# A change to a kernel

A Trainium2 kernel in Tile for eight cores. Each change is traced through the code before it is run; then its result is given, and at the end why.

## The inputs

From the reference program:

~~~python
kernel_name = 'mk_macaron_d1_jaxref_r8_d9d753'
~~~

The reference program's inputs, by name, type and shape, before any split over the cores:

~~~text
L0_attn_x: bfloat16 [32, 256, 128]
L0_attn_Wq: bfloat16 [128, 128]
L0_attn_Wk: bfloat16 [128, 128]
L0_attn_Wv: bfloat16 [128, 128]
L0_attn_Wo: bfloat16 [128, 128]
L0_attn_bo: bfloat16 [128]
L0_ffn_ln1_g: bfloat16 [128]
L0_ffn_ln1_b: bfloat16 [128]
L0_ffn_Wqkv: bfloat16 [128, 384]
L0_ffn_Wproj: bfloat16 [128, 128]
L0_ffn_ln2_g: bfloat16 [128]
L0_ffn_ln2_b: bfloat16 [128]
L0_ffn_Wgate: bfloat16 [128, 8]
L0_ffn_W1: bfloat16 [8, 128, 512]
L0_ffn_b1: bfloat16 [8, 512]
L0_ffn_W2: bfloat16 [8, 512, 128]
L0_ffn_b2: bfloat16 [8, 128]
~~~

## The kernel

This version passes the check below. Parts that the changes do not touch are left out, as marked.

~~~python
import math
import ml_dtypes
import numpy as np
import concourse.bass as bass
from concourse import mybir
from concourse.kernels.custom_comms.mesh import tile_mesh_allgather_device
dt = mybir.dt
AF = mybir.ActivationFunctionType
ALU = mybir.AluOpType
AX = mybir.AxisListType
F32, F16, BF16 = dt.float32, dt.float16, dt.bfloat16
GROUP = [list(range(8))]
EPS = 1e-5
CAPACITY = 2048.0
def input_shard_spec():
    return {}
def _f32_consts():
    p = np.arange(128)
    f = (p % 64) // 8 % 4
    inv = (1.0 / 10000.0 ** (np.arange(0, 8, 2, dtype=np.float32) / np.float32(8.0))).astype(np.float32)
    ang = np.arange(256, dtype=np.float32)[None, :] * inv[f][:, None]
    cos, sin = np.cos(ang), np.sin(ang)
    sc = np.float32(1.0 / math.sqrt(8.0))
    expw = np.tile(8.0 - np.arange(8, dtype=np.float32), (128, 1))
    return np.concatenate([cos * sc, sin * sc, cos, sin, expw], axis=1).astype(np.float32)
def _bf16_consts():
    p = np.arange(128)
    ident = np.eye(128)
    tri = (p[:, None] <= p[None, :]).astype(np.float64)
    ones = np.ones((128, 128))
    return np.concatenate([ident, tri, ones], axis=1).astype(ml_dtypes.bfloat16)
BIG = 60000.0
def _f16_consts():
    sel = np.zeros((128, 4, 2, 64))
    for hp in range(2):
        sel[48 + hp, :, hp, :] = 1.0
    r = np.arange(64)
    sel[64:, :, :] = BIG * np.eye(64)[:, None, None, :]
    tq = np.zeros((128, 64))
    tk = np.zeros((128, 64))
    tq[64:] = -BIG * (r[None, :] < r[:, None])
    tk[64:] = -BIG * (r[None, :] > r[:, None])
    return np.concatenate([sel.reshape(128, 512), tq, tk], axis=1).astype(np.float16)
class Event:
    t = None
class Proc:
    def __init__(self, prio, gen, t, last):
        self.prio, self.gen, self.t, self.last, self.req = prio, gen, t, last, None
class Order:
    HOP, TABLE, BIAS = 0.2, 1.3, 0.15
    def __init__(self, tokens):
        self.free = {"pe": 0.0, "act": 0.0, "dve": 0.0, "pool": 0.0, "sp": 0.0}
        self.tokens = {k: [(0.0, f"{k}{i}") for i in range(n)] for k, n in tokens.items()}
        self.procs, self.cur, self.table = [], None, None
    def spawn(self, prio, gen):
        c = self.cur
        p = Proc(prio, gen, c.t if c else 0.0, c.last if c else None)
        self.procs.append(p)
        self.step(p, None)
    def step(self, p, value):
        keep, self.cur = self.cur, p
        try:
            p.req = p.gen.send(value)
        except StopIteration:
            self.procs.remove(p)
        self.cur = keep
    def delay(self, d):
        self.cur.t += d
    def fire(self, ev):
        ev.t = self.cur.t
    def put(self, token):
        self.tokens[token.rstrip("0123456789")].append((self.cur.t, token))
    def run(self):
        while self.procs:
            moved = True
            while moved:
                moved = False
                for p in list(self.procs):
                    if isinstance(p.req, Event) and p.req.t is not None:
                        p.t = max(p.t, p.req.t)
                        p.req = None
                        self.step(p, None)
                        moved = True
            best = None
            for p in self.procs:
                if p.req is None or isinstance(p.req, Event):
                    continue
                fastest = None
                for opt in p.req if isinstance(p.req, list) else (p.req,):
                    eng, d, tok, table = (opt + (None, None))[:4]
                    start = max(p.t + (0.0 if p.last == eng else self.HOP), self.free[eng])
                    if tok:
                        if not self.tokens[tok]:
                            continue
                        start = max(start, min(self.tokens[tok])[0] + self.HOP)
                    end = start + d + (self.BIAS if eng == "dve" else 0.0)
                    if fastest is None or end < fastest[0]:
                        fastest = (end, start, eng, d, tok, table)
                if fastest and (best is None or (fastest[1], p.prio) < best[0]):
                    best = ((fastest[1], p.prio), p) + fastest[2:]
            if best is None:
                assert not self.procs, [(p.prio, p.gen.__name__) for p in self.procs]
                return
            (start, _), p, eng, d, tok, table = best
            if table and table != self.table:
                self.table = table
                d += self.TABLE
            got = eng
            if tok:
                got = min(self.tokens[tok])
                self.tokens[tok].remove(got)
                got = got[1]
# ... lines 113 to 115 left out
def kernel(tc, ins, outs):
    nc = tc.nc
    V, S, G, T = nc.vector, nc.scalar, nc.gpsimd, nc.tensor
    out = outs[0]
    PS = bass.MemoryType.PSUM
    cf_d = nc.inline_tensor(_f32_consts(), name="cf32")
    cb_d = nc.inline_tensor(_bf16_consts(), name="cbf16")
    rk_d = nc.inline_tensor(
        np.repeat((np.arange(8)[None, :] < np.arange(8)[:, None]).astype(np.float32), 8, axis=1), name="rkmask"
    )
    ch_d = nc.inline_tensor(_f16_consts(), name="cf16")
    with (
        tc.manual_schedule(engines={mybir.EngineType.PE, mybir.EngineType.Activation, mybir.EngineType.DVE, mybir.EngineType.Pool}),
        tc.tile_pool(name="const", bufs=1) as cp,
        tc.tile_pool(name="state", bufs=1) as sp,
        tc.tile_pool(name="work", bufs=1) as wp,
        tc.tile_pool(name="small", bufs=2) as mp,
        tc.tile_pool(name="psum", bufs=1, space=PS) as psp,
    ):
        cb = cp.tile([128, 128 * 3], BF16, name="cb")
        nc.scalar.dma_start(out=cb[:], in_=cb_d[:, :])
        xin = [cp.tile([128, 4, 128], BF16, name=f"xin{j}") for j in range(2)]
        pid = nc.sync.partition_id()
        def load_x(j):
            xd = ins["L0_attn_x"][bass.ds(pid * 2 + 16 * j, 2), :, :].rearrange("b (q p) d -> p (b q) d", p=128)
            nc.sync.dma_start(out=xin[j][:], in_=xd)
        load_x(0)
        rows = cp.tile([36, 128], BF16, name="rows")
        for i, k in enumerate(["L0_ffn_ln1_g", "L0_ffn_ln1_b", "L0_ffn_ln2_g", "L0_ffn_ln2_b"]):
            nc.sync.dma_start(out=rows[32 + i : 33 + i, :], in_=ins[k][:].rearrange("(o d) -> o d", o=1))
        nc.sync.dma_start(out=rows[0:32, :], in_=ins["L0_ffn_b1"][:, :].rearrange("e (c f) -> (e c) f", f=128))
        wqkv = cp.tile([128, 384], BF16, name="wqkv")
        nc.scalar.dma_start(out=wqkv[:], in_=ins["L0_ffn_Wqkv"][:, :])
        ch = cp.tile([128, 640], F16, name="ch")
        nc.scalar.dma_start(out=ch[:], in_=ch_d[:, :])
        cf = cp.tile([128, 1024 + 8], F32, name="cf")
        nc.scalar.dma_start(out=cf[:], in_=cf_d[:, :])
        load_x(1)
        wproj = cp.tile([128, 128], BF16, name="wproj")
        nc.sync.dma_start(out=wproj[:], in_=ins["L0_ffn_Wproj"][:, :])
        wg = cp.tile([128, 8], BF16, name="wg")
        nc.sync.dma_start(out=wg[:], in_=ins["L0_ffn_Wgate"][:, :])
        bo = cp.tile([1, 128], BF16, name="bo")
        wa = cp.tile([128, 4, 128], BF16, name="wa")
        b2 = cp.tile([32, 4, 128], BF16, name="b2")
        rkm = cp.tile([128, 64], F32, name="rkm")
        w1 = cp.tile([128, 8, 512], BF16, name="w1")
        w2 = cp.tile([128, 8, 4, 128], BF16, name="w2")
        def load_rest():
            for e in range(0, 8, 2):
# ... lines 166 to 172 left out
                )
            yield ("pool", 0.5)
            G.memset(b2[:], 0.0)
            yield ("sp", 3.0)
            for t in range(4):
                nc.sync.dma_start(out=b2[8 * t : 8 * t + 8, t, :], in_=ins["L0_ffn_b2"][:, :])
            nc.sync.dma_start(out=rkm[:], in_=rk_d[bass.ds(pid, 1), :].to_broadcast([128, 64]))
            yield ("sp", 2.5)
            for i, k in enumerate(["L0_attn_Wq", "L0_attn_Wk", "L0_attn_Wv", "L0_attn_Wo"]):
                nc.sync.dma_start(out=wa[:, i, :], in_=ins[k][:, :])
            nc.sync.dma_start(out=bo[:], in_=ins["L0_attn_bo"][:].rearrange("(o d) -> o d", o=1))
            O.delay(2.0)
            yield ("pool", 1.5)
            for j in range(2):
                for hp in range(2):
                    G.tensor_copy(
                        perm(wap[:, j, :])[:, hp, :, :],
                        wa[:, j, :].rearrange("p (c h i) -> p h i c", h=2, i=8)[:, hp, :, :],
                    )
        tabs = (cf[:, 0:512], cf[:, 512:1024])
# ... lines 193 to 196 left out
        qd = [cp.tile([128, 2, 8, 256], F16, name=f"qd{j}") for j in range(3)]
        kz = [cp.tile([128, 8, 4, 2, 64], F16, name=f"kz{j}") for j in range(3)]
        kd = [cp.tile([128, 2, 8, 256], F16, name=f"kd{j}") for j in range(3)]
        qz = [cp.tile([128, 8, 4, 2, 64], F16, name=f"qz{j}") for j in range(3)]
        zsel = ch[:, 0:512].rearrange("p (o c) -> p o c", o=1).to_broadcast([128, 8, 512])
        def clear_copy(d):
            G.memset(d[:, 1, :, :].rearrange("p a t -> p (a t)").bitcast(F32), 0.0)
        def set_mask(eng, d, c0):
            m = ch[:, c0 : c0 + 64].rearrange("p (o c) -> p o c", o=1).to_broadcast([128, 32, 64])
            eng(d[:, 0, :, :].rearrange("p a (b t) -> p (a b) t", t=64), m)
        def set_select(eng, d):
            eng(d[:].rearrange("p a b h t -> p (a b h t)").rearrange("p (u c) -> p u c", c=512), zsel)
        nhalf = cp.tile([128, 8], F32, name="nhalf")
        V.memset(nhalf[:], -0.5)
        euler = cp.tile([128, 32], F32, name="euler")
        V.memset(euler[:], math.e)
        for d in (kd[0], kd[1]):
            clear_copy(d)
        id16 = cp.tile([128, 128], F16, name="id16")
        V.tensor_copy(id16[:], idb)
        id32 = cp.tile([128, 128], F32, name="id32")
        V.tensor_copy(id32[:], idb)
        scr = [nc.dram_tensor(f"scr{i}", [2, 2, 3, 8, 8, 256], F16) for i in range(12)]
        mscr = [nc.dram_tensor(f"mscr{i}", [2, 8, 4, 64], F16) for i in range(12)]
        vz = [cp.tile([128, 2, 4, 8, 18], F16, name=f"vz{j}") for j in range(2)]
        prob = [cp.tile([128, 6 * 512], F16, name=f"prob{i}") for i in range(2)]
        cols = cp.tile([128, 36], F32, name="cols")
        b1c = cols[:, 0:32].rearrange("p (e c) -> p e c", e=8)
        g1c, be1c, g2c, be2c = (cols[:, 32 + i : 33 + i] for i in range(4))
        perm = lambda a: a.rearrange("p (h i c) -> p h i c", h=2, i=8)
        wqr = cp.tile([128, 4, 128], BF16, name="wqr")
        wvf = cp.tile([128, 128], BF16, name="wvf")
        wap = cp.tile([128, 2, 128], BF16, name="wap")
        wv5 = wqkv[:].rearrange("p (c h s i) -> p s h i c", h=2, s=3, i=8)
        O = Order({"m": 2, "st": 3, "mx": 2, "po": 1, "front": 2, "ln": 2, "wv": 2, "cp": 1, "pb": 2})
        table = lambda n: [Event() for _ in range(n)]
        ready_m, ready_s, ready_v, ready_w = table(3), table(3), Event(), Event()
        fed, sent_hi, sent, loaded, filled, max_done, maxed, score_done = (table(12) for _ in range(8))
        valued = table(12)
        def bank(tok, shape, dtype=F32):
            return psp.tile(shape, dtype, tag=tok, name=tok)
        def prepare():
            O.delay(3.5)
            yield ("dve", 0.6)
            set_mask(V.tensor_copy, kd[0], 576)
            O.delay(2.0)
            tok = yield ("pe", 0.2, "m")
            prow = bank(tok, [128, 36], BF16)
            T.transpose(prow[:], rows[:], idb[0:36, 0:36])
            yield ("dve", 0.1)
            V.tensor_copy(cols[:], prow[:])
            prow = None
            O.put(tok)
            for j in (1, 0):
                yield ("dve", 0.9)
                r = perm(wqr[:, 2 * j + 1, :])
                for hp in range(2):
                    V.tensor_copy(perm(wqr[:, 2 * j, :])[:, hp, :, :], wv5[:, j, hp, :, :])
                    V.tensor_scalar(
                        out=r[:, hp, 0:4, :], in0=wv5[:, j, hp, 4:8, :], scalar1=-1.0, scalar2=None, op0=ALU.mult
                    )
                    V.tensor_copy(r[:, hp, 4:8, :], wv5[:, j, hp, 0:4, :])
            O.fire(ready_w)
            yield ("dve", 1.2)
# ... lines 261 to 266 left out
            )
            yield ("pool", 1.0)
            for j in range(2):
                G.memset(vz[j][:].rearrange("p a b c d -> p (a b c d)").bitcast(F32), 0.0)
                for hp in range(2):
                    G.memset(vz[j][64 * hp : 64 * hp + 64, :, :, :, 9 * hp + 8 : 9 * hp + 9], 1.0)
            O.fire(ready_v)
            yield ("dve", 0.6)
            set_mask(V.tensor_copy, kd[1], 576)
            yield ("dve", 1.2)
            set_select(V.tensor_copy, qz[1])
            O.fire(ready_m[1])
            yield ("pool", 1.2)
            clear_copy(qd[0])
            yield ("dve", 0.6)
            set_mask(V.tensor_copy, qd[0], 512)
            yield ("act", 3.5)
            set_select(S.copy, kz[0])
            O.fire(ready_s[0])
            yield ("pool", 2.4)
            clear_copy(qd[1])
            clear_copy(kd[2])
            yield ("dve", 0.6)
            set_mask(V.tensor_copy, qd[1], 512)
            yield ("act", 3.5)
            set_select(S.copy, kz[1])
            O.fire(ready_s[1])
            yield ("pool", 4.0)
            set_mask(G.tensor_copy, kd[2], 576)
            yield ("act", 3.5)
            set_select(S.copy, qz[2])
            O.fire(ready_m[2])
            yield ("pool", 6.0)
            clear_copy(qd[2])
            set_mask(G.tensor_copy, qd[2], 512)
            for t_ in prob:
                G.memset(t_[:, 2048:3072].bitcast(F32), 0.0)
            yield ("act", 3.5)
            set_select(S.copy, kz[2])
            O.fire(ready_s[2])
        x = [sp.tile([128, 4, 128], F32, name=f"x{j}") for j in range(2)]
        xn = [sp.tile([128, 4, 128], F32, name=f"xn{j}") for j in range(2)]
        h2 = [sp.tile([128, 512], F16, name=f"h2_{j}") for j in range(2)]
        h2lo = [sp.tile([128, 512], F16, name=f"h2lo_{j}") for j in range(2)]
        saved = sp.tile([128, 4, 4, 128], F16, name="saved")
        def stats(src, double, k):
            yield ("dve", 0.4)
            st = wp.tile([128, 2, 6], F32, tag="bst" + k, name="bst")
            mv = wp.tile([128, 2, 2], F32, tag="mv" + k, name="mv")
            ve = wp.tile([128, 2, 2], F32, tag="ve" + k, name="ve")
            r = wp.tile([128, 2, 2], F32, tag="r" + k, name="r")
            for t in range(2):
                V.bn_stats(st[:, t, :], src[:, t, :])
            O.delay(0.1)
            yield ("dve", 0.15)
            for t in range(2):
                V.bn_aggr(mv[:, t, :], st[:, t, :])
            O.delay(0.1)
            yield ("dve", 0.15)
            V.tensor_scalar(out=ve[:, 0, :], in0=mv[:, :, 1], scalar1=EPS, scalar2=None, op0=ALU.add)
            if double:
                V.tensor_scalar(
                    out=ve[:, 1, :], in0=mv[:, :, 1], scalar1=1.0 + EPS, scalar2=EPS * EPS, op0=ALU.mult, op1=ALU.add
                )
            n = 2 if double else 1
            yield ("pool", 0.98 if double else 0.66)
            G.tensor_tensor(
                out=r[:, 0:n, :], in0=ve[:, 0:n, :], in1=nhalf[:, 0 : 2 * n].rearrange("p (a t) -> p a t", t=2), op=ALU.pow
            )
            return mv, r, ve[:, 1, :]
        def normalize(dst, src, mv, r, vec, k):
            yield ("dve", 0.1)
            nm = wp.tile([128, 2], F32, tag="nmr" + k, name="nmr")
            V.scalar_tensor_tensor(out=nm[:], in0=mv[:, :, 0], scalar=-1.0, in1=r, op0=ALU.mult, op1=ALU.mult)
            vec = (yield [("act", 0.78), ("dve", 0.6)]) == "dve"
            for t in range(2):
                if vec:
                    V.tensor_scalar(
                        out=dst[:, t, :], in0=src[:, t, :], scalar1=r[:, t : t + 1], scalar2=nm[:, t : t + 1],
                        op0=ALU.mult, op1=ALU.add,
                    )
                else:
                    S.activation(dst[:, t, :], src[:, t, :], AF.Identity, bias=nm[:, t : t + 1], scale=r[:, t : t + 1])
        def turned(src, d32, gcol, bcol, vec):
            tok = yield ("pe", 0.3, "m")
            p = bank(tok, [128, 256])
            for t in range(2):
                T.transpose(p[:, 128 * t : 128 * t + 128], src[:, t, :], id32[:])
# ... lines 355 to 366 left out
        copy_on = {"dve": V.tensor_copy, "act": S.copy, "pool": G.tensor_copy}
        def split(hi, lo, d32, vec):
            copy_on[(yield [("dve", 0.2), ("act", 0.28)])](hi, d32[:])
            (V if (yield [("dve", 0.35), ("pool", 0.65)]) == "dve" else G).tensor_tensor(out=lo, in0=d32[:], in1=hi, op=ALU.subtract)
        SC = 1.0 / math.sqrt(8.0)
        GATHER = 8.0
        flat = lambda a: a.rearrange("p (o f) -> p o f", o=1)
        def front(A, b, vec):
# ... lines 375 to 380 left out
            W = lambda shape, dtype, tag: wp.tile(shape, dtype, tag=tag + k, name=tag)
# ... lines 382 to 384 left out
            if rope:
                A["scale"][b] = mp.tile([128, 2], F32, tag=f"scale{b}", name="scale")
# ... lines 387 to 396 left out
            def send(w, a, b_):
                for hp in range(2):
                    yield ("sp", 0.5)
                    nc.sync.dma_start(
                        out=sd[w, hp, a:b_, :, :, :].rearrange("s i c t -> (i c) s t"),
                        in_=hl[64 * hp : 64 * hp + 64, w, a:b_, :],
                    )
            def lower(w, hi32, f):
                lo = hl[:, w, 1 if w else 2, :]
                if f is not None:
                    yield ("dve", 0.34)
                    V.scalar_tensor_tensor(out=lo, in0=hi32[0][:, w, :], scalar=f, in1=hl[:, w, 0, :], op0=ALU.mult, op1=ALU.subtract)
                else:
                    e_ = V if (yield [("dve", 0.35), ("pool", 0.65)]) == "dve" else G
                    e_.tensor_tensor(out=lo, in0=hi32, in1=hl[:, w, 0, :], op=ALU.subtract)
                copy_on[(yield [("dve", 0.13), ("pool", 0.35), ("act", 0.28)])](hl[:, w, 2 if w else 1, :], hl[:, w, 0, :])
# ... lines 413 to 452 left out
                def rest(tok):
                    for w in (1, 0):
                        yield from lower(w, held, 1.0 if w else SC)
                        if w == 0:
                            held.clear()
                            O.put(tok)
                        yield gate[w]
                        yield from send(w, 1, 3)
                        O.fire(gate[2 + w])
# ... lines 462 to 476 left out
            for hp in range(2):
                for kp in range(2):
                    copy_on[(yield [("dve", 0.2), ("act", 0.16)])](
                        vz[j][64 * hp : 64 * hp + 64, bb, kp::2, :, 9 * hp : 9 * hp + 8],
                        pv[64 * kp : 64 * kp + 64, :, :].rearrange("p k (c h i) -> p k c h i", h=2, i=8)[:, :, :, hp, :],
                    )
            pv = None
            O.put(tok)
            O.fire(valued[idx])
            for w in (1, 0):
                yield gate[2 + w]
            O.fire(sent[idx])
            O.put(k)
        def loads(idx):
            yield sent_hi[idx]
            if idx >= 3:
                yield max_done[idx - 3]
            n, sd = idx % 3, scr[idx]
            yield ready_m[n]
            O.delay(1.6)
            for hp in range(2):
                yield ("sp", 0.4)
                nc.sync.dma_start(
                    out=kd[n][8 * hp : 8 * hp + 8, :, :, :].rearrange("p c a t -> p c (a t)"),
                    in_=flat(sd[1, hp, 0, :, :, :].rearrange("i c t -> i (c t)")).to_broadcast([8, 2, 2048]),
                )
                yield ("sp", 0.55)
                nc.sync.dma_start(
                    out=qz[n][8 * hp : 8 * hp + 8, :, :, hp, :],
                    in_=sd[0, hp, 0, :, :, :].rearrange("i c (b t) -> i c b t", b=4),
                )
            O.delay(2.0)
            O.fire(loaded[idx])
        def loads_s(idx):
            yield sent[idx]
            yield loaded[idx]
            if idx >= 3:
                yield score_done[idx - 3]
            n, sd = idx % 3, scr[idx]
            yield ready_s[n]
            O.delay(1.6)
            yield ("sp", 0.4)
            nc.sync.dma_start(
                out=qd[n][0:48, :, :, :].rearrange("p c a t -> p c (a t)"),
                in_=flat(sd[0, :, :, :, :, :].rearrange("h s i c t -> (h s i) (c t)")).to_broadcast([48, 2, 2048]),
            )
            for hp in range(2):
                yield ("sp", 0.55)
                nc.sync.dma_start(
                    out=kz[n][24 * hp : 24 * hp + 24, :, :, hp, :],
                    in_=sd[1, hp, :, :, :, :].rearrange("s i c (b t) -> (s i) c b t", b=4),
                )
            O.delay(2.2)
            O.fire(filled[idx])
        VIA_ACT = ()
        def maxima():
            for idx in range(12):
                yield loaded[idx]
                raw = mp.tile([128, 2, 5, 8], F32, tag="raw", name="raw")
                copied = None
                if idx in VIA_ACT:
                    yield ("pe", 0.0, "cp")
                    copied = wp.tile([128, 5, 512], BF16, tag="copied", name="copied")
                box = []
                for n in (0, 5, 1, 6, 2, 7, 3, 8, 4, 9):
                    tok = yield ("pe", 0.27, "mx")
                    O.cur.prio = 10 * idx
                    O.spawn(10 * idx, reduce_bank(tok, idx, n, max_bank(tok, idx, n), raw, copied, box))
                O.fire(max_done[idx])
        def max_bank(tok, idx, n):
            m_ = idx % 3
            gg, p = divmod(n, 5)
            mx = bank(tok, [128, 512])
            jobs = [(p, 3, 0), (p, 2, 256), (p, 0, 448)] if p < 4 else [(c, 1, 128 * c) for c in range(4)]
            for x_, (c, i, o) in enumerate(jobs):
                c += 4 * gg
                lw = qz[m_][:, c, i, :, :].rearrange("p h t -> p (h t)")
                if i:
                    T.matmul(
                        mx[:, o : o + 64 * i], lw, kd[m_][:, 1, c, 0 : 64 * i], start=x_ == 0, stop=False
                    )
                t0 = 64 * i
                T.matmul(
                    mx[:, o + 64 * i : o + 64 * i + 64], lw, kd[m_][:, 0, c, t0 : t0 + 64],
                    start=False, stop=x_ == len(jobs) - 1,
                )
            return mx
        def reduce_bank(tok, idx, n, mx, raw, copied, box):
            gg, p = divmod(n, 5)
            if copied is not None and gg == 0:
                yield ("act", 0.48)
                S.copy(copied[:, p, :], mx[:])
            else:
                yield ("dve", 0.6)
                V.tensor_reduce(
                    out=raw[:, gg, p, :], in_=mx[:].rearrange("p (s k) -> p s k", k=64), axis=AX.X, op=ALU.max, negate=True
                )
            mx = None
            O.put(tok)
            box.append(n)
            if copied is not None and p == 4 and gg == 0:
                c = copied[:].rearrange("p b (s k) -> p (b s) k", k=64)
                for k, d in ((32, 0.75), (16, 0.4), (8, 0.25)):
                    O.delay(0.1)
                    yield ("dve", d)
                    V.tensor_tensor(out=c[:, :, 0:k], in0=c[:, :, 0:k], in1=c[:, :, k : 2 * k], op=ALU.max)
                O.delay(0.1)
                yield ("dve", 0.4)
                V.tensor_reduce(
                    out=raw[:, 0, :, :].rearrange("p b s -> p (b s)"), in_=c[:, :, 0:8], axis=AX.X, op=ALU.max, negate=True
                )
                copied = c = None
                O.put("cp0")
                box.append("tree")
                if len(box) < 11:
                    return
            elif len(box) < (11 if idx in VIA_ACT else 10):
                return
            O.delay(0.1)
            yield ("dve", 0.4)
            nm = mp.tile([128, 2, 4, 4], F16, tag="nm", name="nm")
            V.tensor_copy(nm[:, :, :, 0], raw[:, :, 0:4, 7])
            V.tensor_reduce(out=nm[:, :, :, 3], in_=raw[:, :, 0:4, 0:4], axis=AX.X, op=ALU.min)
            V.tensor_reduce(out=nm[:, :, :, 2], in_=raw[:, :, 0:4, 4:7], axis=AX.X, op=ALU.min)
            V.tensor_reduce(
                out=nm[:, :, :, 1], in_=raw[:, :, 4, :].rearrange("p g (c s) -> p g c s", s=2), axis=AX.X, op=ALU.min
            )
            ms = mscr[idx]
            tok = yield ("pe", 0.1, "m")
            pn = bank(tok, [32, 128], F16)
            T.transpose(pn[:], nm[:].rearrange("p g c i -> p (g c i)"), id16[:])
            e_ = yield [("act", 0.16), ("dve", 0.13)]
            nmT = wp.tile([32, 128], F16, tag=f"nmT{idx % 6}", name="nmT")
            copy_on[e_](nmT[:], pn[:])
            pn = None
            O.put(tok)
            if idx >= 3:
                yield score_done[idx - 3]
            yield ready_s[idx % 3]
            yield ("pool", 0.55)
            G.dma_start(
                out=ms[:, :, :, :].rearrange("h c i q -> (c i) h q"), in_=nmT[:].rearrange("p (h q) -> p h q", h=2)
            )
            O.delay(1.7)
            yield ("pool", 0.55)
            G.dma_start(
                out=qd[idx % 3][48:50, :, :, :].rearrange("p c a t -> p c (a t)"),
                in_=flat(ms[:, :, :, :].rearrange("h c i q -> h (c i q)")).to_broadcast([2, 2, 2048]),
            )
            O.delay(2.6)
            O.fire(maxed[idx])
        def score_bank(tok, idx, gg, p):
            m_ = idx % 3
            st = bank(tok, [128, 512])
            if p < 4:
                jobs = [(p, 0, 0, 1, 0), (p, 0, 1, 3, 64), (p, 1, 2, 2, 256), (p, 2, 2, 1, 384), (p, 2, 3, 1, 448)]
            else:
                jobs = [(c, kb, kb, 1, 128 * c + 32 * (kb - 1)) for c in range(4) for kb in (1, 3)]
            for x_, (c, kb, qb, n, o) in enumerate(jobs):
                c += 4 * gg
                t0 = 64 * qb
                T.matmul(
                    st[:, o : o + 64 * n], kz[m_][:, c, kb, :, :].rearrange("p h t -> p (h t)"),
                    qd[m_][:, 0 if kb == qb else 1, c, t0 : t0 + 64 * n], start=x_ == 0, stop=x_ == len(jobs) - 1,
                )
            return st
        def exp_bank(tok, st, p, pr, box, before, done):
            yield before
            yield ("act", 0.48, None, "exp")
            if p < 4:
                S.activation(pr[:, 512 * p : 512 * p + 512], st[:], AF.Exp)
            else:
                zp = pr[:, 2048:3072].rearrange("p (s z q) -> p s z q", z=2, q=64)
                S.activation(zp[:, :, 1, :], st[:].rearrange("p (s q) -> p s q", q=64), AF.Exp)
            st = None
            O.put(tok)
            box.append(p)
            if len(box) == 5:
                O.fire(done)
        def pv_pair(b, gg, p, pr, po):
            j, bb = divmod(b, 2)
            c = 4 * gg + p
            o, z = 512 * p, 2048 + 256 * p
            first = c == 0
            for qt, kb, o_ in (
                (0, 0, o), (0, 1, z), (1, 0, o + 128), (1, 1, o + 256), (1, 2, o + 384), (1, 3, z + 128),
            ):
                T.matmul(
                    po[:, qt, c, :], pr[:, o_ : o_ + 128], vz[j][:, bb, kb, c, :], start=first, stop=c == 7 and kb == 3,
                )
                first = False
        def scores(A, b, before, done):
            idx = 4 * A["ly"] + b
            O.cur.prio = 10 * idx + 1
            yield filled[idx]
            yield maxed[idx]
            yield valued[idx]
            expd, units = table(2), []
            for gg in range(2):
                k = yield ("pe", 0.0, "pb")
                pr = prob[int(k[-1])]
                units.append((k, pr))
                box = []
                for p in range(5):
                    tok = yield ("pe", 0.27, "st")
                    O.spawn(
                        10 * idx + 1, exp_bank(tok, score_bank(tok, idx, gg, p), p, pr, box, before, expd[gg])
                    )
                if gg == 0:
                    O.spawn(10 * idx + 2, weigh(A, b, units, expd))
            O.fire(score_done[idx])
            yield expd[1]
            O.fire(done)
        def weigh(A, b, units, expd):
            tok = None
            for gg in range(2):
                yield expd[gg]
                k, pr = units[gg]
                for p in range(4):
                    if tok is None:
                        tok = yield ("pe", 0.14, "po")
                        po = bank(tok, [128, 2, 8, 18])
                    else:
                        yield ("pe", 0.14)
                    pv_pair(b, gg, p, pr, po)
                O.put(k)
            O.spawn(O.cur.prio, weigh_end(A, b, tok, po))
            po = None
        def weigh_end(A, b, tok, po):
            wo, bias = A["wo"], A["bias"]
            po4 = po[:].rearrange("p a c (h i) -> p a (c h) i", h=2)
            k = yield ("dve", 0.27, "wv")
            rl = wp.tile([128, 2, 16, 1], F32, tag="rl" + k, name="rl")
            V.reciprocal(rl[:], po4[:, :, :, 8:9])
            O.delay(0.1)
            yield ("dve", 0.34)
            on = wp.tile([128, 2, 16, 8], F16, tag="on" + k, name="on")
            V.tensor_tensor(out=on[:], in0=po4[:, :, :, 0:8], in1=rl[:].to_broadcast([128, 2, 16, 8]), op=ALU.mult)
            po = po4 = None
            O.put(tok)
            tok = yield ("pe", 0.13, "m")
            pt = bank(tok, [128, 256], F16)
            for qb in range(2):
                T.transpose(pt[:, 128 * qb : 128 * qb + 128], on[:, qb, :, :].rearrange("p h i -> p (h i)"), id16[:])
            e_ = yield [("act", 0.27), ("dve", 0.2)]
            oT = wp.tile([128, 256], F16, tag="oT" + k, name="oT")
            copy_on[e_](oT[:], pt[:])
            pt = None
            O.put(tok)
            tok = yield ("pe", 0.2, "m")
            py = bank(tok, [128, 2, 128])
            for qb in range(2):
                T.matmul(py[:, qb, :], oT[:, 128 * qb : 128 * qb + 128], wo, start=qb == 0, stop=qb == 1 and bias is None)
            if bias is not None:
                T.matmul(
                    py[:], oneb[0:1, :], bias.rearrange("p (o d) -> p o d", o=1).to_broadcast([1, 2, 128]),
                    start=False, stop=True,
                )
            box, py = [py], None
            yield from A["emit"](b, box, tok)
            O.put(k)
        def tl(tag, dtype=F32):
            return mp.tile([128, 4, 8], dtype, tag=tag, name=tag)
        bc = lambda a: a.rearrange("p (t o) -> p t o", o=1).to_broadcast([128, 4, 8])
        ew = expw.rearrange("p (o e) -> p o e", o=1).to_broadcast([128, 4, 8])
        def onehot(src, mxv, tag):
# ... lines 743 to 750 left out
            wm = mp.tile([128, 4], F32, tag=tag + "m", name=tag + "m")
# ... lines 752 to 758 left out
        def route(j, box, tok, mkb, ge, exp_ok):
# ... lines 760 to 766 left out
            mx1 = mp.tile([128, 4], F32, tag="mx1", name="mx1")
# ... lines 768 to 774 left out
            def power():
                if exp_ok():
                    yield ("act", 0.12, None, "exp")
                    S.activation(ee[:], ex[:], AF.Exp)
                else:
                    yield ("pool", 5.5)
                    G.tensor_tensor(out=ee[:], in0=euler[:].rearrange("p (t e) -> p t e", t=4), in1=ex[:], op=ALU.pow)
                O.fire(powered)
# ... lines 783 to 789 left out
            mx2 = mp.tile([128, 4], F32, tag="mx2", name="mx2")
# ... lines 791 to 794 left out
            mkb[j] = mp.tile([128, 4, 8], BF16, tag=f"mkb{j}", name="mkb")
            V.tensor_tensor(out=mkb[j][:], in0=oh1[:], in1=oh2[:], op=ALU.add)
            def gates():
                yield powered
                yield ("dve", 0.1)
                sm = mp.tile([128, 4], F32, tag="sm", name="sm")
# ... lines 801 to 803 left out
                rs_ = mp.tile([128, 4], F32, tag="rs_", name="rs_")
# ... lines 805 to 807 left out
                g_ = mp.tile([128, 4, 8], F32, tag=f"ge{j}", name="ge")
# ... lines 809 to 816 left out
        def ffn(ly, finish, src):
            A = {
# ... lines 819 to 821 left out
            turned_ = table(4)
            def emit(b, box, tok):
                j, bb = divmod(b, 2)
                xs = xn[j][:, 2 * bb : 2 * bb + 2, :]
# ... lines 826 to 835 left out
            def after(b, j, bb, xs, cs):
# ... lines 837 to 839 left out
                xh = wp.tile([128, 2, 128], F32, tag="xh" + k, name="xh")
                yield from normalize(xh, xs, mv, r[:, 0, :], vec, k)
                d32 = wp.tile([128, 256], F32, tag="d32" + k, name="d32")
# ... lines 843 to 862 left out
            def settle(j):
# ... lines 864 to 869 left out
                mine = mp.tile([128, 8], F32, tag="mine", name="mine")
# ... lines 871 to 873 left out
                every = mp.tile([128, 8, 8], F32, tag=f"every{j}", name="every")
# ... lines 875 to 882 left out
                cn = mp.tile([128, 4, 8], F32, tag=f"cn{j}", name="cn")
# ... lines 884 to 888 left out
                if j == 0:
                    yield ("dve", 0.25)
                    A["room"] = mp.tile([128, 8], F32, tag="room", name="room")
# ... lines 892 to 896 left out
                wev = mp.tile([128, 8, 8], F32, tag="wev", name="wev")
# ... lines 898 to 900 left out
                off = mp.tile([128, 8], F32, tag="off", name="off")
# ... lines 902 to 904 left out
                lim = mp.tile([128, 1, 8], F32, tag="lim", name="lim")
# ... lines 906 to 915 left out
                gk = mp.tile([128, 4, 8], F32, tag=f"gk{j}", name="gk")
# ... lines 917 to 920 left out
                def put_in():
                    for s_, e in enumerate(aside):
                        yield ("dve", 1.05)
                        combine(j, e, saved[:, s_, :, :])
                    O.fire(A["emptied"][j])
# ... lines 926 to 930 left out
                geT = mp.tile([32, 128], F16, tag=f"geT{j}", name="geT")
# ... lines 932 to 942 left out
            def combine(j, e, y):
                for t in range(4):
                    V.scalar_tensor_tensor(
                        out=xn[j][:, t, :], in0=y[:, t, :], scalar=kept[j][:, t, e : e + 1], in1=xn[j][:, t, :],
                        op0=ALU.mult, op1=ALU.add,
                    )
                one_less(j)
            left = [9, 9]
            def one_less(j):
                left[j] -= 1
                if left[j] == 0:
                    finish(j)
            A["aside"], A["emptied"], settled = [[], []], table(2), table(2)
            def moe(j, before, done):
                prio = 40 * ly + 35 + 20 * j
                gelued, units = table(8), []
# ... lines 959 to 979 left out
                def gather(e, pe, tok):
                    if len(A["aside"][j]) == 4:
                        yield settled[j]
                    yield ("dve", 1.05 if j in kept else 0.6)
                    if j in kept:
                        combine(j, e, pe)
                    else:
                        V.tensor_copy(saved[:, len(A["aside"][j]), :, :], pe[:])
                        A["aside"][j].append(e)
                    pe = None
                    O.put(tok)
                def gelu(tok, ph, hm, c, e, box):
                    yield before
                    yield ("act", 0.59, None, "gelu")
                    S.activation(hm[:, c, :], ph[:], AF.Gelu, bias=b1c[:, e, c : c + 1])
                    ph = None
                    O.put(tok)
                    box.append(c)
                    if len(box) == 4:
                        O.fire(gelued[e])
# ... lines 1000 to 1018 left out
        def finish_first(j):
            V.scalar_tensor_tensor(out=x[j][:], in0=xn[j][:], scalar=0.5, in1=xin[j][:], op0=ALU.mult, op1=ALU.add)
            for bb in range(2):
                O.fire(fed[4 + 2 * j + bb])
        def emit_mid(b, box, tok):
            j, bb = divmod(b, 2)
            xs = x[j][:, 2 * bb : 2 * bb + 2, :]
            yield ("dve", 0.34)
            V.tensor_tensor(out=xs, in0=xs, in1=box[0][:], op=ALU.add)
            box.clear()
            O.put(tok)
            O.fire(fed[8 + b])
        od = out[:, :, :].rearrange("(j b) (q p) d -> p j (b q) d", j=2, p=128)
        def finish_last(j):
            xo = sp.tile([128, 512], BF16, name=f"xo{j}")
# ... lines 1034 to 1051 left out
        PHASES = [(A1, 0), (A1, 1), (A1, 4), (A1, 2), (A1, 3), (A1, 5), (A2, 0), (A2, 1), (A2, 2), (A2, 3), (A3, 0), (A3, 1), (A3, 4), (A3, 2), (A3, 3), (A3, 5)]
# ... lines 1053 to 1061 left out
        def phases():
            before = Event()
            O.fire(before)
            for A, what in PHASES:
                done = Event()
                if what < 4:
                    yield from scores(A, what, before, done)
                else:
                    yield from A["moe"](what - 4, before, done)
                before = done
# ... lines 1072 to 1074 left out
~~~

## The check

Each version is built for the chip and then run in the instruction-level simulator with its race detector on. The run must end, and the outputs must be finite and agree with the reference within bounds. A version can fail by a data race, a semaphore race, a deadlock, NaN or inf, wrong values, a read of memory that it has not written, or a refusal by the build. The simulator fills memory that was never written with NaN and refuses most reads of bytes that still belong to an earlier tile. Tile gives a tile its slot at its first write; tiles of one tag take their slots in the order in which the code first writes them, while other ready work may be reordered; a deadlock over slots is found when the kernel is built. The race detector takes semaphore waits and drains, with what follows from them, as order. Queue order serves between TensorE's matmuls and transposes, except in the row-tile case below; on another engine it does not order a compute instruction's write after an earlier compute instruction's read, whatever the distance. It also counts as data races, when nothing orders them, two engines on one PSUM bank and 32-partition quadrant, reads included; two matmuls from different row tiles of one tiling mode into one bank and quadrant; and two Pool instructions in which different Q7 cores both read or both write the same 16 partitions, the cores being counted from each operand's start partition. A wait on an engine's compute instruction covers its earlier compute instructions. Most reads of SBUF or PSUM bytes last written under another tensor's name are refused, padding included.

## Change 1, to the kernel above

~~~diff
--- before.py
+++ after.py
@@ -32,15 +32,14 @@
 BIG = 60000.0
 def _f16_consts():
     sel = np.zeros((128, 4, 2, 64))
-    for hp in range(2):
-        sel[48 + hp, :, hp, :] = 1.0
     r = np.arange(64)
     sel[64:, :, :] = BIG * np.eye(64)[:, None, None, :]
     tq = np.zeros((128, 64))
     tk = np.zeros((128, 64))
     tq[64:] = -BIG * (r[None, :] < r[:, None])
     tk[64:] = -BIG * (r[None, :] > r[:, None])
-    return np.concatenate([sel.reshape(128, 512), tq, tk], axis=1).astype(np.float16)
+    pair = np.kron(np.eye(2), np.ones((64, 64)))
+    return np.concatenate([sel.reshape(128, 512), tq, tk, np.tile(np.eye(64), (2, 1)), pair], axis=1).astype(np.float16)
 class Event:
     t = None
 class Proc:
@@ -146,7 +145,7 @@
         nc.sync.dma_start(out=rows[0:32, :], in_=ins["L0_ffn_b1"][:, :].rearrange("e (c f) -> (e c) f", f=128))
         wqkv = cp.tile([128, 384], BF16, name="wqkv")
         nc.scalar.dma_start(out=wqkv[:], in_=ins["L0_ffn_Wqkv"][:, :])
-        ch = cp.tile([128, 640], F16, name="ch")
+        ch = cp.tile([128, 832], F16, name="ch")
         nc.scalar.dma_start(out=ch[:], in_=ch_d[:, :])
         cf = cp.tile([128, 1024 + 8], F32, name="cf")
         nc.scalar.dma_start(out=cf[:], in_=cf_d[:, :])
@@ -217,7 +216,6 @@
         id32 = cp.tile([128, 128], F32, name="id32")
         V.tensor_copy(id32[:], idb)
         scr = [nc.dram_tensor(f"scr{i}", [2, 2, 3, 8, 8, 256], F16) for i in range(12)]
-        mscr = [nc.dram_tensor(f"mscr{i}", [2, 8, 4, 64], F16) for i in range(12)]
         vz = [cp.tile([128, 2, 4, 8, 18], F16, name=f"vz{j}") for j in range(2)]
         prob = [cp.tile([128, 6 * 512], F16, name=f"prob{i}") for i in range(2)]
         cols = cp.tile([128, 36], F32, name="cols")
@@ -228,10 +226,11 @@
         wvf = cp.tile([128, 128], BF16, name="wvf")
         wap = cp.tile([128, 2, 128], BF16, name="wap")
         wv5 = wqkv[:].rearrange("p (c h s i) -> p s h i c", h=2, s=3, i=8)
-        O = Order({"m": 2, "st": 3, "mx": 2, "po": 1, "front": 2, "ln": 2, "wv": 2, "cp": 1, "pb": 2})
+        O = Order({"m": 2, "st": 3, "mx": 2, "po": 1, "front": 2, "ln": 2, "wv": 2, "dg": 4, "pb": 2})
         table = lambda n: [Event() for _ in range(n)]
         ready_m, ready_s, ready_v, ready_w = table(3), table(3), Event(), Event()
-        fed, sent_hi, sent, loaded, filled, max_done, maxed, score_done = (table(12) for _ in range(8))
+        fed, sent_hi, sent, loaded, filled, max_done, score_done = (table(12) for _ in range(7))
+        maxed = [table(2) for _ in range(12)]
         valued = table(12)
         def bank(tok, shape, dtype=F32):
             return psp.tile(shape, dtype, tag=tok, name=tok)
@@ -528,20 +527,16 @@
                 )
             O.delay(2.2)
             O.fire(filled[idx])
-        VIA_ACT = ()
         def maxima():
             for idx in range(12):
                 yield loaded[idx]
-                raw = mp.tile([128, 2, 5, 8], F32, tag="raw", name="raw")
-                copied = None
-                if idx in VIA_ACT:
-                    yield ("pe", 0.0, "cp")
-                    copied = wp.tile([128, 5, 512], BF16, tag="copied", name="copied")
-                box = []
-                for n in (0, 5, 1, 6, 2, 7, 3, 8, 4, 9):
-                    tok = yield ("pe", 0.27, "mx")
-                    O.cur.prio = 10 * idx
-                    O.spawn(10 * idx, reduce_bank(tok, idx, n, max_bank(tok, idx, n), raw, copied, box))
+                for gg in range(2):
+                    raw = mp.tile([128, 5, 8], F32, tag="raw", name="raw")
+                    box = []
+                    for p in range(5):
+                        tok = yield ("pe", 0.27, "mx")
+                        O.cur.prio = 10 * idx
+                        O.spawn(10 * idx, reduce_bank(tok, idx, gg, p, max_bank(tok, idx, 5 * gg + p), raw, box))
                 O.fire(max_done[idx])
         def max_bank(tok, idx, n):
             m_ = idx % 3
@@ -561,71 +556,37 @@
                     start=False, stop=x_ == len(jobs) - 1,
                 )
             return mx
-        def reduce_bank(tok, idx, n, mx, raw, copied, box):
-            gg, p = divmod(n, 5)
-            if copied is not None and gg == 0:
-                yield ("act", 0.48)
-                S.copy(copied[:, p, :], mx[:])
-            else:
-                yield ("dve", 0.6)
-                V.tensor_reduce(
-                    out=raw[:, gg, p, :], in_=mx[:].rearrange("p (s k) -> p s k", k=64), axis=AX.X, op=ALU.max, negate=True
-                )
+        minus = {}
+        def reduce_bank(tok, idx, gg, p, mx, raw, box):
+            yield ("dve", 0.6)
+            V.tensor_reduce(
+                out=raw[:, p, :], in_=mx[:].rearrange("p (s k) -> p s k", k=64), axis=AX.X, op=ALU.max, negate=True
+            )
             mx = None
             O.put(tok)
-            box.append(n)
-            if copied is not None and p == 4 and gg == 0:
-                c = copied[:].rearrange("p b (s k) -> p (b s) k", k=64)
-                for k, d in ((32, 0.75), (16, 0.4), (8, 0.25)):
-                    O.delay(0.1)
-                    yield ("dve", d)
-                    V.tensor_tensor(out=c[:, :, 0:k], in0=c[:, :, 0:k], in1=c[:, :, k : 2 * k], op=ALU.max)
-                O.delay(0.1)
-                yield ("dve", 0.4)
-                V.tensor_reduce(
-                    out=raw[:, 0, :, :].rearrange("p b s -> p (b s)"), in_=c[:, :, 0:8], axis=AX.X, op=ALU.max, negate=True
-                )
-                copied = c = None
-                O.put("cp0")
-                box.append("tree")
-                if len(box) < 11:
-                    return
-            elif len(box) < (11 if idx in VIA_ACT else 10):
+            box.append(p)
+            if len(box) < 5:
                 return
             O.delay(0.1)
             yield ("dve", 0.4)
-            nm = mp.tile([128, 2, 4, 4], F16, tag="nm", name="nm")
-            V.tensor_copy(nm[:, :, :, 0], raw[:, :, 0:4, 7])
-            V.tensor_reduce(out=nm[:, :, :, 3], in_=raw[:, :, 0:4, 0:4], axis=AX.X, op=ALU.min)
-            V.tensor_reduce(out=nm[:, :, :, 2], in_=raw[:, :, 0:4, 4:7], axis=AX.X, op=ALU.min)
+            nm = mp.tile([128, 4, 4], F16, tag="nm", name="nm")
+            V.tensor_copy(nm[:, :, 0], raw[:, 0:4, 7])
+            V.tensor_reduce(out=nm[:, :, 3], in_=raw[:, 0:4, 0:4], axis=AX.X, op=ALU.min)
+            V.tensor_reduce(out=nm[:, :, 2], in_=raw[:, 0:4, 4:7], axis=AX.X, op=ALU.min)
             V.tensor_reduce(
-                out=nm[:, :, :, 1], in_=raw[:, :, 4, :].rearrange("p g (c s) -> p g c s", s=2), axis=AX.X, op=ALU.min
+                out=nm[:, :, 1], in_=raw[:, 4, :].rearrange("p (c s) -> p c s", s=2), axis=AX.X, op=ALU.min
             )
-            ms = mscr[idx]
-            tok = yield ("pe", 0.1, "m")
-            pn = bank(tok, [32, 128], F16)
-            T.transpose(pn[:], nm[:].rearrange("p g c i -> p (g c i)"), id16[:])
-            e_ = yield [("act", 0.16), ("dve", 0.13)]
-            nmT = wp.tile([32, 128], F16, tag=f"nmT{idx % 6}", name="nmT")
-            copy_on[e_](nmT[:], pn[:])
-            pn = None
-            O.put(tok)
-            if idx >= 3:
-                yield score_done[idx - 3]
-            yield ready_s[idx % 3]
-            yield ("pool", 0.55)
-            G.dma_start(
-                out=ms[:, :, :, :].rearrange("h c i q -> (c i) h q"), in_=nmT[:].rearrange("p (h q) -> p h q", h=2)
+            k = yield ("dve", 0.0, "dg")
+            e_ = yield [("dve", 0.65), ("pool", 2.4)]
+            dg = wp.tile([128, 4, 256], F16, tag=k, name="dg")
+            (V if e_ == "dve" else G).tensor_tensor(
+                out=dg[:].rearrange("p c (i q) -> p (c i) q", q=64),
+                in0=ch[:, 640:704].rearrange("p (o q) -> p o q", o=1).to_broadcast([128, 16, 64]),
+                in1=nm[:].rearrange("p c (i o) -> p (c i) o", o=1).to_broadcast([128, 16, 64]), op=ALU.mult,
             )
-            O.delay(1.7)
-            yield ("pool", 0.55)
-            G.dma_start(
-                out=qd[idx % 3][48:50, :, :, :].rearrange("p c a t -> p c (a t)"),
-                in_=flat(ms[:, :, :, :].rearrange("h c i q -> h (c i q)")).to_broadcast([2, 2, 2048]),
-            )
-            O.delay(2.6)
-            O.fire(maxed[idx])
-        def score_bank(tok, idx, gg, p):
+            minus[idx, gg] = (k, dg)
+            O.fire(maxed[idx][gg])
+        def score_bank(tok, idx, gg, p, dg):
             m_ = idx % 3
             st = bank(tok, [128, 512])
             if p < 4:
@@ -637,7 +598,19 @@
                 t0 = 64 * qb
                 T.matmul(
                     st[:, o : o + 64 * n], kz[m_][:, c, kb, :, :].rearrange("p h t -> p (h t)"),
-                    qd[m_][:, 0 if kb == qb else 1, c, t0 : t0 + 64 * n], start=x_ == 0, stop=x_ == len(jobs) - 1,
+                    qd[m_][:, 0 if kb == qb else 1, c, t0 : t0 + 64 * n], start=x_ == 0, stop=False,
+                )
+            sel = ch[:, 704:832]
+            if p < 4:
+                T.matmul(st[:, 0:256], sel, dg[:, p, :], start=False, stop=False)
+                T.matmul(
+                    st[:, 256:512].rearrange("p (z t) -> p z t", z=2), sel,
+                    dg[:, p, 128:256].rearrange("p (o t) -> p o t", o=1).to_broadcast([128, 2, 128]), start=False, stop=True,
+                )
+            else:
+                T.matmul(
+                    st[:].rearrange("p (c z t) -> p c z t", c=4, z=2), sel,
+                    dg[:].rearrange("p c (i t) -> p c i t", i=4)[:, :, 1::2, :], start=False, stop=True,
                 )
             return st
         def exp_bank(tok, st, p, pr, box, before, done):
@@ -669,19 +642,22 @@
             idx = 4 * A["ly"] + b
             O.cur.prio = 10 * idx + 1
             yield filled[idx]
-            yield maxed[idx]
             yield valued[idx]
             expd, units = table(2), []
             for gg in range(2):
+                yield maxed[idx][gg]
+                kd_, dg = minus.pop((idx, gg))
                 k = yield ("pe", 0.0, "pb")
                 pr = prob[int(k[-1])]
                 units.append((k, pr))
                 box = []
                 for p in range(5):
-                    tok = yield ("pe", 0.27, "st")
+                    tok = yield ("pe", 0.5, "st")
                     O.spawn(
-                        10 * idx + 1, exp_bank(tok, score_bank(tok, idx, gg, p), p, pr, box, before, expd[gg])
+                        10 * idx + 1, exp_bank(tok, score_bank(tok, idx, gg, p, dg), p, pr, box, before, expd[gg])
                     )
+                dg = None
+                O.put(kd_)
                 if gg == 0:
                     O.spawn(10 * idx + 2, weigh(A, b, units, expd))
             O.fire(score_done[idx])
~~~

### Trace

1. The diff in order.
   - `_f16_consts`: rows 48 and 49 of `sel` become zero; two blocks are appended, `np.tile(np.eye(64), (2, 1))` and `pair`.
   - `ch`: 640 to 832 columns. `mscr` is dropped.
   - Tokens: `"cp": 1` becomes `"dg": 4`; `maxed` becomes 12 tables of 2 events.
   - `maxima`: one `raw` [128,5,8] per (idx, gg) unit.
   - `reduce_bank`: the transpose, `nmT` and the two Pool DMAs go; a multiply writes `dg` [128,4,256] F16, tag `dg0`..`dg3`, and `minus` carries it.
   - `score_bank`: extra matmuls of `dg` into the `st` bank.
   - `scores`: waits `maxed[idx][gg]`, pops `dg`, puts the token back after five banks.

2. Constants. Widths are 512 + 64 + 64 + 64 + 128 = 832, the tile width and the DMA width. `ch[:, 640:704]` is the identity repeated on both halves, `ch[:, 704:832]` is `pair`. `set_mask` offsets 512 and 576 and `zsel` 0:512 have not moved. The unpack has seven names for `range(7)`.

3. Do rows 48 to 127 of `qd` and `kz` still get written? The removed DMA filled `qd[...][48:50]`. `clear_copy(qd[n])` covers `d[:, 1]` on all 128 partitions and `set_mask` covers `d[:, 0]` on all 128, with zero in `tq` rows below 64. `set_select(S.copy, kz[n])` writes all 128 partitions, rows 48 and 49 now zero. All three precede `O.fire(ready_s[n])`, and `loads_s` yields `ready_s[n]` before `filled`. Rows 48 and 49 thus contribute 0 times 0, with no NaN.

4. Does the product give the same subtraction? `max_bank` uses `qz` as stationary, so its output partition is 64h + q. The copy and the three min reductions produce `nm[64h+q, c, i]`, the same slices as before with gg removed. Then `dg[k, c, 64i+q] = eye[k % 64, q] * nm[k, c, i]`. Since `sel[k, m]` is 1 when k and m share a half, the matmul at partition m = 64h + key gives `nm[64h+q, c, i]`: one nonzero term per column, the other 63 in the half zero. The operand is the same F16 value that the old DMA delivered, and each block has its unmasked diagonal or full block, so `nm` is finite and 0 times it is 0.

5. Do the columns agree? For p = 0: jobs place blocks at 0 (qb 0), 64..255 (qb 1..3), 256..383 (qb 2,3), 384 (qb 2), 448 (qb 3). The first addition covers 0:256 with i = 0..3; the second covers 256:512 as two copies of `dg[:, p, 128:256]`, i = 2,3 twice. p = 3 is the same with c = 3 inside this gg's `dg`. For p = 4, offset `128*c + 32*(kb-1)` is 128c for kb 1 and 128c + 64 for kb 3; `[:, :, 1::2, :]` selects i = 1,3. Shapes are [128,4,2,64] on both sides. Every column matches.

6. Accumulation bits. The first job has `start=True`, which clears the bank's bits on the written quadrants; the job widths sum to 64+192+128+64+64 = 512, and to 8 × 64 = 512 for p = 4. Every column's bit is therefore set before the `dg` matmuls, which then add, as the Trainium skill's PSUM page describes for matmuls without first_mm. Only the final matmul has `stop=True`. All have K = 128, one row tile, and output stays within 2 KiB. `exp_bank` is spawned after all of them.

7. Operand legality. The multiply reads two SBUF F16 tensors starting at partition 0, with zero steps in broadcasts, and writes SBUF; neither the DVE nor the Pool form touches PSUM. The cross-quadrant hazard of the vector page does not arise. Matmul operands are F16 SBUF with partition plus three free dims at most.

8. Lifetimes of `dg`. Token `dg0` names a tag in a one-buffer pool. `minus.pop` removes the stored reference, `score_bank` returns, `dg = None` precedes `O.put(kd_)`. The next writer of `dg0` is therefore emitted after the last matmul reading it, so its wait points backwards. `maxed[idx][gg]` fires only after `minus` is set, so the pop finds its key.

9. Can `raw` or `nm`, two buffers each, form a cycle? `raw` now serves 24 units. Its readers for unit n are the `nm` operations, requested 0.1 after the fifth reduction at priority 10·idx, from a process older than those of unit n+1. Unit n+2's first write comes after five reductions of n+1, so the reads of unit n are emitted first.

10. The harder case is `nm`: the multiply waits for a `dg` token, so `nm` of unit n+2 could be emitted ahead of the multiply of unit n. That takes four units holding tokens, two waiting, and a seventh reduced. Unit 6 is idx 3, which needs `loaded[3]`, hence `max_done[0]`. Scoring 0 starts once `filled[0]` fires, and `ready_s[0]` fires in `prepare` before `ready_m[2]`, on which `loaded[2]` depends. A unit costs at least 5 × 0.6 of DVE time, so six units are at least 18, while two banksets of scores need about 5 of ACT time together.

11. The long stalls of scoring. While (A1, 4) runs, units 0..3 are already consumed and units 4..7 take exactly four tokens. Idx 4 and 5 are fed by `finish_first(0)`, and their front and loads stand before maxima, while scores 2 and 3 may go. While (A1, 5) runs, units 8..11 take four; idx 6 and 7 wait on `finish_first(1)`. While (A3, 4) runs, units 20..23 take four and are the last. A seventh unit is not reached in these spans. The inner timings of `moe`, `front` and `settle` are partly left out, so this is a margin, not a proof.

12. Removed waits. `reduce_bank` waited for `score_done[idx - 3]` and `ready_s` only because it wrote `qd`. It no longer does; `loads_s` still waits for both. The fresh `dg` is ordered to PE by Tile's tracked dependency.

13. Space. `dg` adds 4 × 2048 B, `ch` 384 B; `nmT` frees 6 × 256 B, and `raw` and `nm` shrink. Growth is about 6.5 KiB per partition. The visible large tiles, twelve of 8 KiB with weights, `prob` and state, are near 160 KiB of about 208; the left-out tiles prevent a total. PSUM tags are unchanged.

14. Weighing. Arithmetic, columns, bits and first writes all close. The riskiest new access is the `dg` read by the score matmuls, closed by `O.fire(maxed[idx][gg])` after the multiply and `O.put(kd_)` after the matmuls. The remaining doubt is the two-buffer `nm` held during a token wait, which would be a deadlock at build, but four tokens match the four units of each stall. The forecast is a pass.

Verdict before the run: it passes the check (chance of passing: 83 in 100).

### Result

The version produced NaN or inf.

~~~text
concourse.bass_interp.WorkerFailure: Worker process crashed during simulation: 1 (exit code 1), 2 (exit code 1), 3 (exit code 1), 5 (exit code 1), 7 (exit code 1), 8 (exit code 1)
Worker 1 raised bass_rust.NonfiniteError: rl_755 has 16 nonfinite elements, 0.048828125%
(The other workers' errors are in this exception's `raised`, and on stderr.)
~~~

## Trying a fix

Worker 1 reports 16 nonfinite elements in `rl_755`, the reciprocal of the softmax sums in `po`; a sum of zero gives inf. `pv_pair` reads `prob` from column 2048 on. `prepare` clears columns 2048:3072 of both buffers in its last Pool step, after `ready_s[0]` and `ready_s[1]`, and no event that scoring 0 awaits follows that clearing. The two DMAs with `O.delay(1.7)` and `O.delay(2.6)` kept `maxed[0]` late; firing `maxed[idx][gg]` after the multiply lets exponentials come first. A later `G.memset` then erases the diagonal blocks of key blocks 1 and 3, likely the case here: only queries peaked there lose their whole sum. Read before it, the gaps would be unwritten. A repair must put the clearing before scoring; before `ready_s[0]`, which `filled[0]` needs, no new event is required.

~~~diff
--- before.py
+++ after.py
@@ -276,6 +276,8 @@
             set_select(V.tensor_copy, qz[1])
             O.fire(ready_m[1])
-            yield ("pool", 1.2)
+            yield ("pool", 2.4)
             clear_copy(qd[0])
+            for t_ in prob:
+                G.memset(t_[:, 2048:3072].bitcast(F32), 0.0)
             yield ("dve", 0.6)
             set_mask(V.tensor_copy, qd[0], 512)
@@ -296,9 +298,7 @@
             set_select(S.copy, qz[2])
             O.fire(ready_m[2])
-            yield ("pool", 6.0)
+            yield ("pool", 4.8)
             clear_copy(qd[2])
             set_mask(G.tensor_copy, qd[2], 512)
-            for t_ in prob:
-                G.memset(t_[:, 2048:3072].bitcast(F32), 0.0)
             yield ("act", 3.5)
             set_select(S.copy, kz[2])
~~~

Both memsets now precede `O.fire(ready_s[0])`, and every scoring phase follows scoring 0, which waits for `filled[0]`. No exponential can be erased and no gap read unwritten. No tile or byte is added. The shifted Pool estimates change the emission order, so the two-buffer `nm` held during a `dg` wait remains a deadlock risk, and the exact count of 16 is only explained by peaked scores. The missing order is certain, which favours a pass. Chance of passing: 80 in 100.

The patched version passed the check.

The run confirms that the build and the check pass with both buffers cleared before `ready_s[0]`; the chip was not tried. The patch cures the fault: `filled[0]` follows `ready_s[0]`, and each later scoring phase follows the first. All of the change stays; the model only books 1.2 more Pool time before `ready_s[0]`. The run does not show which exponentials were erased. The message speaks against a gap read unwritten, since it names nonfinite elements of `rl` and not a read of unwritten memory in `prob`. Neither hunk was tested alone.

## Why change 1 failed

The deciding rule comes from the code: a one-time clear has to be emitted before the first data write to the same bytes, because Tile keeps the emission order of overlapping accesses and so makes a late clear faithfully erase data. Before the change only modelled time protected these lines: ten reductions, a transpose and two Pool DMAs stood before `maxed[idx]`. A chip executing the failing order would lose the same weights (not run).

The trace in hindsight. Step 12 stopped short. That `reduce_bank` waited for `score_done[idx - 3]` and `ready_s` "only because it wrote `qd`" holds for those two waits, but the step judged the removed block by its data alone and did not ask what its delays held back. Step 3 asked who writes `qd` and `kz`; no step asked it of `pr[:, 2048:3072]`, although `pv_pair` reads all of it and `exp_bank` writes only the z = 1 half.

Printed code showed the gap: none of `filled`, `valued` and `maxed`, for which `scores` waits, is tied to the clear at idx 0. For `valued` this rests on the printed part of `front`, some of whose lines are left out, and on the run. Step 14's claim that "first writes all close" was therefore false, and it named the wrong riskiest place. The `nm` cycle of steps 10 and 11 was left as a margin; the patched version has the same `nm` and `dg` lines and builds. The byte sum of step 13 recounts correctly to 6656 B.

To carry over. When a change removes a slow stage from a modelled emission order, check each one-time clear of a buffer used downstream for an event, or an earlier place in the same process, that puts it before the first data write to the same bytes and before the first read of the bytes that only the clear fills. Modelled delay alone may happen to give that order, but it does not guarantee it.
